# A change to a kernel

A Trainium2 kernel in raw Bass. Each change is traced through the code before it is run; then its result is given, and at the end why.

## The inputs

From the reference program:

~~~python
kernel_name = 'mk_adaln_ffn_d2_seqx_r8_3f1e5d'
~~~

The reference program's inputs, by name, type and shape:

~~~text
x: float32 [64, 32, 512]
itok_B_78_3631: int32 [64]
itok_B_2_6: int32 [64]
L0_cond_log_dt: float32 [32]
L0_cond_C: float32 [32, 64, 2]
L0_cond_log_A_real: float32 [32, 64]
L0_cond_A_imag: float32 [32, 64]
L0_cond_D: float32 [32]
L0_ffn_w1: float32 [1792, 512]
L0_ffn_w1_scale: float32 [14, 4]
L0_ffn_w3: float32 [1792, 512]
L0_ffn_w3_scale: float32 [14, 4]
L0_ffn_w2: float32 [512, 1792]
L0_ffn_w2_scale: float32 [4, 14]
L1_cond_W_gate: float32 [1376, 512]
L1_cond_W_up: float32 [1376, 512]
L1_cond_W_down: float32 [512, 1376]
L1_cond_A_gate: float32 [1, 16, 16, 512]
L1_cond_B_gate: float32 [1, 16, 1376, 16]
L1_cond_A_up: float32 [1, 16, 16, 512]
L1_cond_B_up: float32 [1, 16, 1376, 16]
L1_cond_A_down: float32 [1, 16, 16, 1376]
L1_cond_B_down: float32 [1, 16, 512, 16]
L1_ffn_W: float32 [512, 512]
L1_ffn_b: float32 [512]
~~~

## The kernel

This version passes the check below. Parts that the changes do not touch are left out, as marked.

~~~python
from contextlib import ExitStack
import numpy as np
import concourse.bass as bass
from concourse import mybir
F32 = mybir.dt.float32
F32R = mybir.dt.float32r
BF16 = mybir.dt.bfloat16
I32 = mybir.dt.int32
ALU = mybir.AluOpType
ACT = mybir.ActivationFunctionType
AX = mybir.AxisListType
P = 128
BATCH, HEADS, L = 64, 32, 512
TOK = BATCH * HEADS
KB = L // P
NT = 4
TT = TOK // NT
HPT = HEADS // NT
BPT = BATCH // NT
F0, F1 = 1792, 1376
NF0 = F0 // P
NF1 = -(-F1 // P)
NC0 = NF0 // 2
NC1 = -(-NF1 // 2)
EXP, RANK = 16, 16
GB = P // RANK
NG = BATCH // GB
NSUB = TOK // P
GT = GB * HEADS
NSTATE = 64
NA, NB = 16, 32
KROW = L + P
YD = 3
MAGIC = float(3 << 22)
LN2_HI, LN2_LO = 0.693359375, -2.12194440e-4
LOG2E = 1.4426950408889634
TWO_PI = 6.283185
EPS = 1e-5
def bc(ap, dim, n):
    ap = ap.unsqueeze(dim)
    shape = list(ap.shape)
    shape[dim] = n
    return ap.to_broadcast(shape)
def build(nc, x_t, par, d_row, length, idx, w0, sc0, w1, tab_a, tab_l, tab_bd, wq, bias, rowbase, out):
    with ExitStack() as top:
        scope = [top]
        def sb(name, shape, dt=F32):
            return scope[0].enter_context(nc.sbuf_tensor(name, shape, dt))
        def sem(name):
            return top.enter_context(nc.semaphore(name))
        krev = nc.dram_tensor("krev", (HEADS, KROW), F32, kind="Internal").ap()
        ps_gu = [top.enter_context(nc.psum_tensor(f"ps_gu{i}", [P, 512], F32))[:] for i in range(3)]
        ps_d = top.enter_context(nc.psum_tensor("ps_d", [P, 4, 512], F32))
        ps_t = top.enter_context(nc.psum_tensor("ps_t", [P, 512], F32))
        G_BANK, U_BANK = (0, 2), (1, 0)
# ... lines 56 to 79 left out
        epsb = sb("epsb", [P, 1])
        z = acc[:].rearrange("p k t -> p (k t)").rearrange("p (s n) -> p s n", n=L)
        chain = [0]
        s_chain = sem("s_chain")
        def by_head(t):
            return t[:].rearrange("p k (b h) -> p k b h", h=HEADS)
        def past(eng, s, n):
            if not (isinstance(n, int) and n == 0):
                eng.wait_ge(s, n)
        def mm3(pe, out_ap, st_hi, st_lo, mv_hi, mv_lo, start, stop, skip=False):
            pe.matmul(out_ap, st_hi, mv_hi, start=start, stop=False, skip_group_check=skip)
            pe.matmul(out_ap, st_hi, mv_lo, start=False, stop=False, skip_group_check=skip)
            return pe.matmul(out_ap, st_lo, mv_hi, start=False, stop=stop, skip_group_check=skip)
        s_par, s_drow, s_len, s_ix, s_rb, s_id = (sem(n) for n in ("s_par", "s_drow", "s_len", "s_ix", "s_rb", "s_id"))
        r_row, r_next = sem("r_row"), sem("r_next")
        s_x, s_sc0, s_T = sem("s_x"), sem("s_sc0"), sem("s_T")
        s_grid, s_sin, s_theta, s_sf, s_kp, s_ks, s_kw, s_kz = (sem(n) for n in (
            "s_grid", "s_sin", "s_theta", "s_sf", "s_kp", "s_ks", "s_kw", "s_kz"))
        s_raw0, s_wsc, s_whg, s_wlg, s_whd, s_wld = ([sem(f"{n}{f}") for f in range(2)] for n in (
            "s_raw0_", "s_wsc", "s_whg", "s_wlg", "s_whd", "s_wld"))
        s_conv, s_cmul, s_yhi, s_ylo = sem("s_conv"), sem("s_cmul"), sem("s_yhi"), sem("s_ylo")
# ... lines 101 to 117 left out
        with ExitStack() as layer0:
            scope[0] = layer0
            scale0 = sb("scale0", [P, NF0, 12])
            cmask = sb("cmask", [P, KB, BATCH])
            toep = sb("toep", [P, HPT, L])
            ytmp = sb("ytmp", [P, 2, 2, KB * BATCH])
            w_all = sb("w_all", [P, KB * L])
            par_sb = sb("par_sb", [P, 5, HEADS])
# ... lines 126 to 134 left out
            dm = sb("dm", [1, HEADS, NB])
            onehot = sb("onehot", [1, NA])
            zero = sb("zero", [HEADS, P])
            k_sb = sb("k_sb", [NA, HEADS, NB])
            e2 = sb("e2", [P, 2, HEADS])
            sm = [sb(f"sm{i}", [P, HEADS]) for i in range(16)]
            pin = sb("pin", [P, 9, HEADS])
            pw = sb("pw", [P, 9, HEADS])
            tmp = [sb(f"tmp{i}", [P, 9 * HEADS]) for i in range(4)]
            kint = sb("kint", [P, 9 * HEADS], I32)
            S = sb("S", [P, HEADS, NA])
            S2 = sb("S2", [P, HEADS, NA])
            Fm = sb("Fm", [P, HEADS, NB])
            trig_small = (sb("sin1", [P, HEADS])[:], sb("sin2", [P, HEADS])[:])
            mag = w_all[:, 0:HEADS * (NA + NB)].rearrange("p (h n) -> p h n", h=HEADS)
            theta = toep[:, 0:4].rearrange("p a n -> p (a n)").rearrange("p (h n) -> p h n", n=64)
            trig = toep[:, 4:8].rearrange("p a n -> p (a n)").rearrange("p (h n) -> p h n", n=64)
            rnd = trig
        pk = ps_d[0:NA, 0:2, :].rearrange("a c (h b) -> a (c h) b", b=NB)
        a_hi4, a_lo4, acc4 = by_head(a_hi), by_head(a_lo), by_head(acc)
        conv_bank = (ps_t[:], ps_gu[2])
        acc_tile = [acc4[:, :, :, t * HPT:(t + 1) * HPT] for t in range(NT)]
# ... lines 157 to 186 left out
        CL = NC0 + NC1 - 1
        M1, ML = NC0 * NT, CL * NT
        RL = ML - M1
# ... lines 190 to 200 left out
        def x_tile(a, t, k):
            return a[:, k, :, t * HPT:(t + 1) * HPT]
        def lanes(t):
            return t[:, 0:2].rearrange("p a n -> p (a n)")
        def b_rows(f):
            return lr_raw[:, :, f * 2 * P:(f + 1) * 2 * P]
        def gather(pool, dst, table, group):
            return pool.indirect_dma_start(out=dst, out_offset=None, in_=table,
                                           in_offset=bass.IndirectOffsetOnAxis(ap=group, axis=0))
        with nc.Block() as block:
            @block.sync
            def _(sp):
# ... lines 213 to 221 left out
                with nc.allow_non_contiguous_dma(reason="512 small integers"):
                    for b in range(GB):
                        sp.dma_start(ixr[b * RANK:(b + 1) * RANK, :],
                                     bass.AP(tensor=idx.tensor, offset=b, ap=[[0, RANK], [GB, NG]])).then_inc(s_ix, 16)
                sp.wait_ge(s_grid, 1)
                sp.dma_start(krev[:, L:KROW], zero[:]).then_inc(s_kz, 16)
                sp.wait_ge(s_ks, 1)
                sp.dma_start(krev[:, 0:L].rearrange("h (a b) -> a h b", b=NB), k_sb[:]).then_inc(s_kw, 16)
                sp.wait_ge(s_kw, 16)
                sp.wait_ge(s_kz, 16)
                sp.dma_start(toep[:], bass.AP(tensor=krev.tensor, offset=0,
                                              ap=[[1, P], [KROW, HPT], [1, L]])).then_inc(s_T, 16)
                def weights(c):
                    for f in range(2):
                        sp.wait_ge(s_wlg[f], c)
                        sp.wait_ge(s_wld[f], c)
                        sp.dma_start(raw[:, f].rearrange("p a n -> p (a n)"),
                                     w0[bass.ds(c * 2 + f, 1)].rearrange("a p n -> p (a n)")).then_inc(s_raw0[f], 16)
                weights(1)
                for t in range(1, NT):
                    sp.wait_ge(s_conv, 4 * t)
                    sp.dma_start(toep[:], bass.AP(tensor=krev.tensor, offset=t * HPT * KROW,
                                                  ap=[[1, P], [KROW, HPT], [1, L]])).then_inc(s_T, 16)
                sp.dma_start(w_all[:], wq.rearrange("p k n -> p (k n)")).then_inc(s_wall, 16)
                with sp.Fori(2, NC0) as c:
# ... lines 247 to 274 left out
            def _(pool):
# ... lines 276 to 281 left out
                pool.memset(phase[:, NA:2 * NA], 0.0)
                pool.memset(phase[:, 2 * NA:64], 0.25).then_inc(s_grid, 1)
                pool.iota(lgrid[:, 0:2 * NA], [[0, 2], [-NB, NA]], base=NB * (NA - 1), channel_multiplier=0,
                          allow_small_or_imprecise_dtypes=True)
                pool.iota(lgrid[:, 2 * NA:64], [[-1, NB]], base=NB - 1, channel_multiplier=0,
                          allow_small_or_imprecise_dtypes=True).then_inc(s_grid, 1)
                pool.iota(pos[:], [[P, KB], [0, BATCH]], base=P - 1, channel_multiplier=-1,
                          allow_small_or_imprecise_dtypes=True).then_inc(s_grid, 1)
                pool.memset(lmask[:], 0.5).then_inc(s_grid, 1)
                pool.wait_ge(s_grid, 5)
                lm = lmask[:].rearrange("p (b h) -> p b h", h=HEADS)
                pool.affine_select(out=lm, in_=lm, compare_op=ALU.is_ge, fill=0.0, base=0,
                                   pattern=[[-RANK, GB], [0, HEADS]], channel_multiplier=1).then_inc(s_grid, 1)
                pool.wait_ge(s_grid, 6)
                pool.affine_select(out=lm, in_=lm, compare_op=ALU.is_ge, fill=0.0, base=RANK - 1,
                                   pattern=[[RANK, GB], [0, HEADS]], channel_multiplier=-1).then_inc(s_grid, 1)
                pool.memset(ident_f[:], 0.0).then_inc(s_id, 1)
                pool.wait_ge(s_id, 1)
# ... lines 300 to 318 left out
                def step(t):
                    for g in range(2):
                        gather(pool, lr_raw[:, g], tab_l, rows[:, 2 * t + g:2 * t + g + 1]).then_inc(r_l, 16)
                def lora_down_rows(t):
                    for g in range(2):
                        gather(pool, bd_raw[:, g], tab_bd, rows0[:, 2 * t + g:2 * t + g + 1]).then_inc(r_bd, 16)
# ... lines 325 to 373 left out
            def _(pe):
                pe.wait_ge(s_sf, 4)
                pe.wait_ge(s_grid, 2)
                hb = HEADS // 2
                for c in range(2):
                    pe.matmul(pk[:, c * hb:(c + 1) * hb, :], onehot[:], dm[:, c * hb:(c + 1) * hb, :],
                              start=True, stop=True)
                    for h in range(c * hb, (c + 1) * hb):
                        last = pe.matmul(pk[:, h, :], S[:, h, :], Fm[:, h, :], start=False, stop=True,
                                         skip_group_check=True)
                last.then_inc(s_kp, 1)
                pe.wait_ge(s_x, 16)
                pe.wait_ge(s_id, 2)
                def conv(t):
                    pe.wait_ge(s_T, 16 * (t + 1))
                    for q in range(4):
                        j = 4 * t + q
                        bank = conv_bank[q % 2].rearrange("p (i k b) -> p i k b", i=2, k=KB)
                        if j >= 2:
                            pe.wait_ge(s_cmul, j - 1)
                        if q == 1 and t:
                            pe.wait_ge(s_silu[1], t)
                        for i in range(2):
                            hh = 2 * q + i
                            for d in range(KB):
                                last = pe.matmul(bank[:, i, d:KB, :], toep[:, hh, L - P * (d + 1):L - P * d],
                                                 acc4[:, 0:KB - d, :, t * HPT + hh], start=(d == 0), stop=True,
                                                 skip_group_check=True)
                        last.then_inc(s_conv, 1)
                def chunk(c, first, last_chunk):
                    for t in range(NT):
                        m = c * NT + t
                        if first:
                            conv(t)
                            pe.wait_ge(s_ylo, 4 * (t + 1))
                        for f in range(2):
                            if t == 0:
                                pe.wait_ge(s_wlg[f], c + 1)
                            if not (first and t == 0):
                                pe.wait_ge((s_mul, s_silu)[f][1], m)
                            for k in range(KB):
                                mv = (a_hi4[:, k, :, t * HPT:(t + 1) * HPT], a_lo4[:, k, :, t * HPT:(t + 1) * HPT])
                                last = mm3(pe, ps_gu[G_BANK[f]], gu_hi[:, f, 0, k], gu_lo[:, f, 0, k], *mv,
                                           start=(k == 0), stop=(k == KB - 1))
                            last.then_inc(s_g[f], 1)
                            if f:
                                pe.wait_ge(s_silu[0], m + 1)
                            elif not (first and t == 0):
                                pe.wait_ge(s_mul[0], m)
                            for k in range(KB):
                                mv = (a_hi4[:, k, :, t * HPT:(t + 1) * HPT], a_lo4[:, k, :, t * HPT:(t + 1) * HPT])
                                last = mm3(pe, ps_gu[U_BANK[f]], gu_hi[:, f, 1, k], gu_lo[:, f, 1, k], *mv,
                                           start=(k == 0), stop=(k == KB - 1))
                            last.then_inc(s_u[f], 1)
                        for f in range(2):
                            if t == 0:
                                pe.wait_ge(s_wld[f], c + 1)
                            pe.wait_ge(s_hl[f], m + 1)
                            if f == 0 and not (first and t == 0):
                                pe.wait_ge(s_ev, m)
                            for k in range(KB):
                                last = mm3(pe, ps_d[:, k], dn_hi[:, f, k * P:(k + 1) * P], dn_lo[:, f, k * P:(k + 1) * P],
                                           h_hi[:, f], h_lo[:, f], start=(f == 0), stop=(f == 1), skip=True)
                            last.then_inc(s_d[f], 1)
                chunk(0, True, False)
                with pe.Fori(1, NC0 - 1) as c:
                    chunk(c, False, False)
                chunk(NC0 - 1, False, True)
                def transposes(u, n):
                    pe.wait_ge(c_a[u], n * 16 + 16)
                    past(pe, c_al[u], n)
                    for j in range(2 * KB):
                        last = pe.transpose(a_bank[u][:, j * P:(j + 1) * P], ar_raw[:, u, j * P:(j + 1) * P], ident_f[:])
                    last.then_inc(c_tr[u], 1)
                def pair(i, last_pair):
                    for u in range(2):
# ... lines 450 to 573 left out
                def products(first, end):
                    for s in range(first, end):
                        t = s // 4
                        pe.wait_ge(e_qt, s // 2 + 1)
                        if s >= 2:
                            pe.wait_ge(e_yb, s - 1)
                        for k in range(KB):
                            at = (s % 2) * L + k * P
                            last = pe.matmul(ps_y[s % 2], q_t[:, (s % 4) // 2, t, at:at + P], w_q[:, k],
                                             start=(k == 0), stop=(k == KB - 1))
                        last.then_inc(e_y, 1)
                ahead(0)
                for t in range(NT):
# ... lines 587 to 605 left out
                    for s in range(4):
                        sl = slice(s * P, (s + 1) * P)
                        last = mm3(pe, ps_d[:, s], h_hi[:, 1, sl], h_lo[:, 1, sl], bd_hi[:, s // 2], bd_lo[:, s // 2],
                                   start=False, stop=True, skip=True)
                    last.then_inc(q_bd, 1)
                products(2, 3)
                quantised(2)
# ... lines 613 to 615 left out
                products(4, NSUB)
            @block.scalar
            def _(act):
                act.wait_ge(s_theta, 1)
                act.activation(trig_small[0], sm[3][:], ACT.Sin, scale=TWO_PI).then_inc(s_sin, 1)
                act.activation(trig_small[1], sm[3][:], ACT.Sin, scale=TWO_PI / 2).then_inc(s_sin, 1)
                act.activation(trig, theta, ACT.Sin, scale=TWO_PI).then_inc(s_sin, 1)
                for f in range(2):
                    act.wait_ge(s_wsc[f], 1)
                    act.activation(gu_hi[:, f].rearrange("p a k n -> p (a k n)"),
                                   raw[:, f, 0:2].rearrange("p a n -> p (a n)"), ACT.Copy).then_inc(s_whg[f], 1)
                    act.activation(dn_hi[:, f], raw[:, f, 2], ACT.Copy).then_inc(s_whd[f], 1)
                def chunk(c, first, last_chunk):
                    for t in range(NT):
                        m = c * NT + t
                        if first:
                            for q in range(4):
                                h0 = t * HPT + 2 * q
                                act.wait_ge(s_cmul, 4 * t + q + 1)
                                act.activation(a_hi4[:, :, :, h0:h0 + 2].rearrange("p k b h -> p h k b"),
                                               ytmp[:, q % 2].rearrange("p h (k b) -> p h k b", k=KB), ACT.Copy).then_inc(s_yhi, 1)
                        for f in range(2):
                            act.wait_ge(s_g[f], m + 1)
                            if not (first and t == 0):
                                act.wait_ge(s_hl[f], m)
                            act.activation(s_act[:, f], ps_gu[G_BANK[f]], ACT.Silu).then_inc(s_silu[f], 1)
                            act.wait_ge(s_mul[f], m + 1)
                            if not (first and t == 0):
                                act.wait_ge(s_d[f], m)
                            act.activation(h_hi[:, f], s_act[:, f], ACT.Copy).then_inc(s_hh[f], 1)
                            if t == NT - 1:
                                if last_chunk:
                                    act.wait_ge(s_raw0[f], 16 * (NC0 + 1))
                                else:
                                    act.wait_ge(s_wsc[f], c + 2)
                                act.wait_ge(s_u[f], m + 1)
                                act.activation(gu_hi[:, f].rearrange("p a k n -> p (a k n)"),
                                               raw[:, f, 0:2].rearrange("p a n -> p (a n)"), ACT.Copy).then_inc(s_whg[f], 1)
                        if last_chunk:
                            for k in range(KB):
                                if k < KB - 1:
                                    act.wait_ge(s_evk, (KB - 1) * t + k + 1)
                                else:
                                    act.wait_ge(s_ev, m + 1)
                                act.activation(x_tile(a_hi4, t, k), x_tile(acc4, t, k), ACT.Copy).then_inc(s_x1h, 1)
                        if t == NT - 1:
                            for f in range(2):
                                act.wait_ge(s_d[f], m + 1)
                                act.activation(dn_hi[:, f], raw[:, f, 2], ACT.Copy).then_inc(s_whd[f], 1)
# ... lines 665 to 813 left out
            def _(dve):
                def link(ins):
                    chain[0] += 1
                    ins.then_inc(s_chain, 1)
                    dve.wait_ge(s_chain, chain[0])
                def ts(o, i, a, b, op0, op1=None):
                    link(dve.tensor_scalar(o, i, a, b, op0, op1) if op1 is not None
                         else dve.tensor_scalar(o, i, a, None, op0))
                def tt(o, i, j, op):
                    link(dve.tensor_tensor(o, i, j, op))
                def stt(o, i, s, j, op0, op1):
                    link(dve.scalar_tensor_tensor(out=o, in0=i, scalar=s, in1=j, op0=op0, op1=op1))
                def poly_expm1(p, r):
                    ts(p, r, 1.0 / 5040, None, ALU.mult)
                    for c in (1.0 / 720, 1.0 / 120, 1.0 / 24, 1.0 / 6, 0.5, 1.0):
                        stt(p, p, c, r, ALU.add, ALU.mult)
                def exp32(o, i, n):
                    xc, k, r, p = (t[:, 0:n] for t in tmp)
                    ki = kint[:, 0:n]
                    ts(xc, i, -87.0, 88.0, ALU.max, ALU.min)
                    ts(k, xc, LOG2E, MAGIC, ALU.mult, ALU.add)
                    ts(k, k, MAGIC, None, ALU.subtract)
                    stt(r, k, -LN2_HI, xc, ALU.mult, ALU.add)
                    stt(r, k, -LN2_LO, r, ALU.mult, ALU.add)
                    poly_expm1(p, r)
                    ts(ki, k, 127.0, float(1 << 23), ALU.add, ALU.mult)
                    stt(o, p, 1.0, ki.bitcast(F32), ALU.add, ALU.mult)
                dve.wait_ge(s_par, 16)
                exp32(e2[:].rearrange("p a h -> p (a h)"), par_sb[:, 0:2].rearrange("p a h -> p (a h)"), 2 * HEADS)
                dt, ea = e2[:, 0], e2[:, 1]
                ai_in, c_re, c_im = par_sb[:, 2], par_sb[:, 3], par_sb[:, 4]
                ar, ai, ut, r0, em, y, nr, ni, den, wr, wi, cr, ci, c1, c2, t0 = (t[:] for t in sm)
                stt(ar, ea, -1.0, dt, ALU.mult, ALU.mult)
                tt(ai, ai_in, dt, ALU.mult)
                ts(ut, ai, 0.15915494309189535, None, ALU.mult)
                ts(r0, ut, MAGIC, MAGIC, ALU.add, ALU.subtract)
                tt(r0, ut, r0, ALU.subtract)
                dve.wait_ge(s_grid, 3)
                link(dve.memset(phase[64:P, 2 * NA:64], 0.0))
                tt(theta, bc(r0, 2, 64), bc(lgrid[:], 1, HEADS), ALU.mult)
                tt(theta, theta, bc(phase[:], 1, HEADS), ALU.add)
                ts(rnd, theta, MAGIC, MAGIC, ALU.add, ALU.subtract)
                dve.tensor_tensor(theta, theta, rnd, ALU.subtract).then_inc(s_theta, 1)
                tt(pin[:], bc(ar, 1, 9), bc(pow2[:], 2, HEADS), ALU.mult)
                exp32(pw[:].rearrange("p a h -> p (a h)"), pin[:].rearrange("p a h -> p (a h)"), 9 * HEADS)
                link(dve.memset(mag[:, :, NA - 1:NA], 1.0))
                link(dve.memset(mag[:, :, NA + NB - 1:NA + NB], 1.0))
                for k in range(5):
                    n, e = 1 << k, NA + NB
                    tt(mag[:, :, e - 2 * n:e - n], mag[:, :, e - n:e], bc(pw[:, k], 2, n), ALU.mult)
                for k in range(4):
                    n, e = 1 << k, NA
                    tt(mag[:, :, e - 2 * n:e - n], mag[:, :, e - n:e], bc(pw[:, 5 + k], 2, n), ALU.mult)
                ts(y, ar, -60.0, 1.0 / 64, ALU.max, ALU.mult)
                poly_expm1(em, y)
                for _ in range(6):
                    stt(em, em, 2.0, em, ALU.add, ALU.mult)
                dve.wait_ge(s_sin, 2)
                sn, sh = trig_small[0], trig_small[1]
                tt(t0, sh, sh, ALU.mult)
                ts(t0, t0, 2.0, None, ALU.mult)
                tt(nr, em, t0, ALU.mult)
                tt(nr, em, nr, ALU.subtract)
                tt(nr, nr, t0, ALU.subtract)
                stt(ni, em, 1.0, sn, ALU.add, ALU.mult)
                tt(den, ea, ea, ALU.mult)
                tt(t0, ai_in, ai_in, ALU.mult)
                tt(den, den, t0, ALU.add)
                link(dve.reciprocal(den, den))
                tt(wr, ni, ai_in, ALU.mult)
                tt(t0, nr, ea, ALU.mult)
                tt(wr, wr, t0, ALU.subtract)
                tt(wr, wr, den, ALU.mult)
                tt(wi, ni, ea, ALU.mult)
                tt(t0, nr, ai_in, ALU.mult)
                tt(wi, wi, t0, ALU.add)
                stt(wi, wi, -1.0, den, ALU.mult, ALU.mult)
                tt(cr, c_re, wr, ALU.mult)
                tt(t0, c_im, wi, ALU.mult)
                tt(cr, cr, t0, ALU.subtract)
                tt(ci, c_re, wi, ALU.mult)
                tt(t0, c_im, wr, ALU.mult)
                tt(ci, ci, t0, ALU.add)
                ts(c1[0:64], cr[0:64], 2.0, None, ALU.mult)
                ts(c1[64:P], ci[64:P], -2.0, None, ALU.mult)
                ts(c2[0:64], ci[0:64], -2.0, None, ALU.mult)
                ts(c2[64:P], cr[64:P], -2.0, None, ALU.mult)
                dve.wait_ge(s_sin, 3)
                tt(S[:], bc(c1, 2, NA), trig[:, :, 0:NA], ALU.mult)
                tt(S2[:], bc(c2, 2, NA), trig[:, :, NA:2 * NA], ALU.mult)
                tt(S[:], S[:], S2[:], ALU.add)
                dve.tensor_tensor(S[:], S[:], mag[:, :, 0:NA], ALU.mult).then_inc(s_sf, 1)
                dve.tensor_tensor(Fm[:], trig[:, :, 2 * NA:64], mag[:, :, NA:NA + NB], ALU.mult).then_inc(s_sf, 1)
                dve.wait_ge(s_drow, 16)
                dve.tensor_copy(dm[:, :, NB - 1], drow[:]).then_inc(s_sf, 1)
                dve.memset(onehot[:, NA - 1:NA], 1.0).then_inc(s_sf, 1)
                dve.wait_ge(s_kp, 1)
                dve.tensor_copy(k_sb[:], pk).then_inc(s_ks, 1)
                dve.wait_ge(s_len, 16)
                link(dve.tensor_copy(len_f[:], len_i[:]))
                dve.wait_ge(s_grid, 4)
                link(dve.tensor_tensor(cmask[:], pos[:], bc(len_f[:], 1, KB), ALU.is_lt))
                dve.wait_ge(s_sc0, 16)
                for f in range(2):
                    dve.wait_ge(s_raw0[f], 16)
                    w = raw[:, f].rearrange("p a (k n) -> p (a k) n", n=P)
                    dve.tensor_tensor(w, w, bc(scale0[:, f], 2, P), ALU.mult).then_inc(s_wsc[f], 1)
                for f in range(2):
                    dve.wait_ge(s_whg[f], 1)
# ... lines 923 to 925 left out
                    dve.wait_ge(s_whd[f], 1)
                    dve.tensor_tensor(dn_lo[:, f], raw[:, f, 2], dn_hi[:, f].bitcast(F32), ALU.subtract).then_inc(s_wld[f], 1)
                def low_half(t, q):
                    j = 4 * t + q
                    h0 = t * HPT + 2 * q
                    dve.wait_ge(s_yhi, j + 1)
                    hv = a_hi4[:, :, :, h0:h0 + 2].rearrange("p k b h -> p h k b").bitcast(F32)
                    dve.tensor_tensor(a_lo4[:, :, :, h0:h0 + 2].rearrange("p k b h -> p h k b"),
                                      ytmp[:, q % 2].rearrange("p h (k b) -> p h k b", k=KB), hv, ALU.subtract).then_inc(s_ylo, 1)
                def chunk(c, first, last_chunk):
                    for t in range(NT):
                        m = c * NT + t
                        if first:
                            for q in range(4):
                                dve.wait_ge(s_conv, 4 * t + q + 1)
                                if 4 * t + q >= 2:
                                    dve.wait_ge(s_yhi, 4 * t + q - 1)
                                    dve.wait_ge(s_ylo, 4 * t + q - 1)
                                dve.tensor_tensor(ytmp[:, q % 2], conv_bank[q % 2].rearrange("p (i n) -> p i n", i=2),
                                                  bc(cmask[:].rearrange("p k b -> p (k b)"), 1, 2), ALU.mult).then_inc(s_cmul, 1)
                                if q:
                                    low_half(t, q - 1)
                            low_half(t, 3)
                        for f in range(2):
                            dve.wait_ge(s_u[f], m + 1)
                            dve.wait_ge(s_silu[f], m + 1)
                            dve.tensor_tensor(s_act[:, f], s_act[:, f], ps_gu[U_BANK[f]], ALU.mult).then_inc(s_mul[f], 1)
                            dve.wait_ge(s_hh[f], m + 1)
                            if not (first and t == 0):
                                dve.wait_ge(s_d[f], m)
                            dve.tensor_tensor(h_lo[:, f], s_act[:, f], h_hi[:, f].bitcast(F32), ALU.subtract).then_inc(s_hl[f], 1)
                            if t == NT - 1:
                                dve.wait_ge(s_whg[f], c + 2)
                                dve.tensor_tensor(gu_lo[:, f].rearrange("p a k n -> p (a k n)"),
                                                  raw[:, f, 0:2].rearrange("p a n -> p (a n)"),
                                                  gu_hi[:, f].rearrange("p a k n -> p (a k n)").bitcast(F32),
                                                  ALU.subtract).then_inc(s_wlg[f], 1)
                        if t == 1 and not last_chunk:
                            for f in range(2):
                                dve.wait_ge(s_raw0[f], c * 16 + 32)
                                w = raw[:, f].rearrange("p a (k n) -> p (a k) n", n=P)
                                sc = scale0[:, bass.ds(c * 2 + (2 + f), 1)].rearrange("p a c -> p (a c)")
                                dve.tensor_tensor(w, w, bc(sc, 2, P), ALU.mult).then_inc(s_wsc[f], 1)
                        dve.wait_ge(s_d[1], m + 1)
                        if last_chunk:
                            for k in range(KB + 1):
                                if k < KB:
                                    v = x_tile(acc4, t, k)
                                    dve.tensor_tensor(v, v, ps_d[:, k].rearrange("p (b h) -> p b h", h=HPT),
                                                      ALU.add).then_inc(s_evk if k < KB - 1 else s_ev, 1)
                                if k:
                                    dve.wait_ge(s_x1h, KB * t + k)
                                    dve.tensor_tensor(x_tile(a_lo4, t, k - 1), x_tile(acc4, t, k - 1),
                                                      x_tile(a_hi4, t, k - 1).bitcast(F32), ALU.subtract).then_inc(s_x1l, 1)
                        else:
                            dve.tensor_tensor(acc_tile[t], acc_tile[t],
                                              ps_d[:].rearrange("p k (b h) -> p k b h", h=HPT), ALU.add).then_inc(s_ev, 1)
                        if t == NT - 1:
                            for f in range(2):
                                dve.wait_ge(s_whd[f], c + 2)
                                dve.tensor_tensor(dn_lo[:, f], raw[:, f, 2], dn_hi[:, f].bitcast(F32),
                                                  ALU.subtract).then_inc(s_wld[f], 1)
                dve.wait_ge(s_id, 2)
                dve.tensor_copy(ident_b[:], ident_f[:]).then_inc(s_id, 1)
                chunk(0, True, False)
                dve.wait_ge(s_wall, 16)
                dve.tensor_reduce(wsum[:], w_all[:], AX.X, ALU.add, apply_absolute_value=True).then_inc(s_wsum, 1)
                with dve.Fori(1, NC0 - 1) as c:
                    chunk(c, False, False)
                chunk(NC0 - 1, False, True)
                def split(u, n):
                    dve.wait_ge(c_ah[u], n + 1)
                    dve.tensor_tensor(ar_lo[:, u].rearrange("p k n -> p (k n)"), a_bank[u],
                                      ar_hi[:, u].rearrange("p k n -> p (k n)").bitcast(F32), ALU.subtract).then_inc(c_al[u], 1)
                def pair(i, last_pair):
                    for u in range(2):
# ... lines 1002 to 1016 left out
                def link(ins):
                    chain[0] += 1
                    ins.then_inc(s_chain, 1)
                    dve.wait_ge(s_chain, chain[0])
# ... lines 1021 to 1172 left out
def kernel(**inputs):
# ... lines 1174 to 1176 left out
    def stack2(v):
        return np.concatenate([v, v], axis=0)
# ... lines 1179 to 1189 left out
    def slots(gate, up, down, rows_reversed):
        return np.stack([by_block(gate, rows_reversed), by_block(up, rows_reversed),
                         down.reshape(L, -1, P).transpose(1, 2, 0)], axis=2).reshape(-1, P, 3 * L)
# ... lines 1193 to 1217 left out
    for name, v in lay.items():
        v = np.ascontiguousarray(v)
        arrays["in_" + name] = v
        args.append(nc.dram_tensor("in_" + name, v.shape, mybir.dt.from_np(v.dtype), kind="ExternalInput").ap())
    args.append(nc.dram_tensor("out_0", (BATCH, HEADS, L), F32, kind="ExternalOutput").ap())
# ... lines 1223 to 1226 left out
~~~

## The check

Each version is built for the chip and then run in the instruction-level simulator with its race detector on. The run must end, and the outputs must be finite and agree with the reference within bounds. A version can fail by a data race, a semaphore race, a deadlock, NaN or inf, wrong values, a read of memory that it has not written, or a refusal by the build. The simulator fills memory that was never written with NaN and refuses most reads of bytes that still belong to an earlier tile. The race detector takes semaphore waits and drains, with what follows from them, as order. Queue order serves between TensorE's matmuls and transposes, except in the row-tile case below; on another engine it does not order a compute instruction's write after an earlier compute instruction's read, whatever the distance. It also counts as data races, when nothing orders them, two engines on one PSUM bank and 32-partition quadrant, reads included; two matmuls from different row tiles of one tiling mode into one bank and quadrant; and two Pool instructions in which different Q7 cores both read or both write the same 16 partitions, the cores being counted from each operand's start partition. A wait on an engine's compute instruction covers its earlier compute instructions. Most reads of SBUF or PSUM bytes last written under another tensor's name are refused, padding included.

## Change 1, to the kernel above

~~~diff
--- before.py
+++ after.py
@@ -80,6 +80,7 @@
         epsb = sb("epsb", [P, 1])
         z = acc[:].rearrange("p k t -> p (k t)").rearrange("p (s n) -> p s n", n=L)
         chain = [0]
+        pool_chain = [0]
         s_chain = sem("s_chain")
         def by_head(t):
             return t[:].rearrange("p k (b h) -> p k b h", h=HEADS)
@@ -93,8 +94,10 @@
         s_par, s_drow, s_len, s_ix, s_rb, s_id = (sem(n) for n in ("s_par", "s_drow", "s_len", "s_ix", "s_rb", "s_id"))
         r_row, r_next = sem("r_row"), sem("r_next")
         s_x, s_sc0, s_T = sem("s_x"), sem("s_sc0"), sem("s_T")
-        s_grid, s_sin, s_theta, s_sf, s_kp, s_ks, s_kw, s_kz = (sem(n) for n in (
-            "s_grid", "s_sin", "s_theta", "s_sf", "s_kp", "s_ks", "s_kw", "s_kz"))
+        s_grid, s_sin, s_theta, s_sf, s_kp, s_ks, s_kz = (sem(n) for n in (
+            "s_grid", "s_sin", "s_theta", "s_sf", "s_kp", "s_ks", "s_kz"))
+        s_kw = [sem(f"s_kw{i}") for i in range(2)]
+        s_step, s_pw, s_mag, s_coef, s_plink, s_T0 = (sem(n) for n in ("s_step", "s_pw", "s_mag", "s_coef", "s_plink", "s_T0"))
         s_raw0, s_wsc, s_whg, s_wlg, s_whd, s_wld = ([sem(f"{n}{f}") for f in range(2)] for n in (
             "s_raw0_", "s_wsc", "s_whg", "s_wlg", "s_whd", "s_wld"))
         s_conv, s_cmul, s_yhi, s_ylo = sem("s_conv"), sem("s_cmul"), sem("s_yhi"), sem("s_ylo")
@@ -225,12 +228,16 @@
                                      bass.AP(tensor=idx.tensor, offset=b, ap=[[0, RANK], [GB, NG]])).then_inc(s_ix, 16)
                 sp.wait_ge(s_grid, 1)
                 sp.dma_start(krev[:, L:KROW], zero[:]).then_inc(s_kz, 16)
-                sp.wait_ge(s_ks, 1)
-                sp.dma_start(krev[:, 0:L].rearrange("h (a b) -> a h b", b=NB), k_sb[:]).then_inc(s_kw, 16)
-                sp.wait_ge(s_kw, 16)
-                sp.wait_ge(s_kz, 16)
-                sp.dma_start(toep[:], bass.AP(tensor=krev.tensor, offset=0,
-                                              ap=[[1, P], [KROW, HPT], [1, L]])).then_inc(s_T, 16)
+                for i, hs in enumerate((slice(0, HPT), slice(HPT, HEADS))):
+                    sp.wait_ge(s_ks, i + 1)
+                    sp.dma_start(krev[hs, 0:L].rearrange("h (a b) -> a h b", b=NB), k_sb[:, hs]).then_inc(s_kw[i], 16)
+                    if i == 0:
+                        sp.wait_ge(s_kw[0], 16)
+                        sp.wait_ge(s_kz, 16)
+                        for n in range(2):
+                            sp.dma_start(toep[:, n * (HPT // 2):(n + 1) * (HPT // 2)],
+                                         bass.AP(tensor=krev.tensor, offset=n * (HPT // 2) * KROW,
+                                                 ap=[[1, P], [KROW, HPT // 2], [1, L]])).then_inc((s_T0, s_T)[n], 16)
                 def weights(c):
                     for f in range(2):
                         sp.wait_ge(s_wlg[f], c)
@@ -238,6 +245,7 @@
                         sp.dma_start(raw[:, f].rearrange("p a n -> p (a n)"),
                                      w0[bass.ds(c * 2 + f, 1)].rearrange("a p n -> p (a n)")).then_inc(s_raw0[f], 16)
                 weights(1)
+                sp.wait_ge(s_kw[1], 16)
                 for t in range(1, NT):
                     sp.wait_ge(s_conv, 4 * t)
                     sp.dma_start(toep[:], bass.AP(tensor=krev.tensor, offset=t * HPT * KROW,
@@ -287,6 +295,66 @@
                           allow_small_or_imprecise_dtypes=True).then_inc(s_grid, 1)
                 pool.iota(pos[:], [[P, KB], [0, BATCH]], base=P - 1, channel_multiplier=-1,
                           allow_small_or_imprecise_dtypes=True).then_inc(s_grid, 1)
+                def link(ins):
+                    pool_chain[0] += 1
+                    ins.then_inc(s_plink, 1)
+                    pool.wait_ge(s_plink, pool_chain[0])
+                def ts(o, i, a, b, op0, op1=None):
+                    link(pool.tensor_scalar(o, i, a, b, op0, op1) if op1 is not None
+                         else pool.tensor_scalar(o, i, a, None, op0))
+                def tt(o, i, j, op):
+                    link(pool.tensor_tensor(o, i, j, op))
+                def stt(o, i, s, j, op0, op1):
+                    link(pool.scalar_tensor_tensor(out=o, in0=i, scalar=s, in1=j, op0=op0, op1=op1))
+                def poly_expm1(p, r):
+                    ts(p, r, 1.0 / 5040, None, ALU.mult)
+                    for c in (1.0 / 720, 1.0 / 120, 1.0 / 24, 1.0 / 6, 0.5, 1.0):
+                        stt(p, p, c, r, ALU.add, ALU.mult)
+                dt, ea = e2[:, 0], e2[:, 1]
+                ai_in, c_re, c_im = par_sb[:, 2], par_sb[:, 3], par_sb[:, 4]
+                ar, ai, ut, r0, em, y, nr, ni, den, wr, wi, cr, ci, c1, c2, t0 = (t[:] for t in sm)
+                pool.wait_ge(s_par, 16)
+                pool.wait_ge(s_step, 1)
+                ts(y, ar, -60.0, 1.0 / 64, ALU.max, ALU.mult)
+                poly_expm1(em, y)
+                for _ in range(6):
+                    stt(em, em, 2.0, em, ALU.add, ALU.mult)
+                pool.wait_ge(s_sin, 2)
+                sn, sh = trig_small[0], trig_small[1]
+                tt(t0, sh, sh, ALU.mult)
+                ts(t0, t0, 2.0, None, ALU.mult)
+                tt(nr, em, t0, ALU.mult)
+                tt(nr, em, nr, ALU.subtract)
+                tt(nr, nr, t0, ALU.subtract)
+                stt(ni, em, 1.0, sn, ALU.add, ALU.mult)
+                tt(den, ea, ea, ALU.mult)
+                tt(t0, ai_in, ai_in, ALU.mult)
+                tt(den, den, t0, ALU.add)
+                link(pool.reciprocal(den, den))
+                tt(wr, ni, ai_in, ALU.mult)
+                tt(t0, nr, ea, ALU.mult)
+                tt(wr, wr, t0, ALU.subtract)
+                tt(wr, wr, den, ALU.mult)
+                tt(wi, ni, ea, ALU.mult)
+                tt(t0, nr, ai_in, ALU.mult)
+                tt(wi, wi, t0, ALU.add)
+                stt(wi, wi, -1.0, den, ALU.mult, ALU.mult)
+                tt(cr, c_re, wr, ALU.mult)
+                tt(t0, c_im, wi, ALU.mult)
+                tt(cr, cr, t0, ALU.subtract)
+                tt(ci, c_re, wi, ALU.mult)
+                tt(t0, c_im, wr, ALU.mult)
+                tt(ci, ci, t0, ALU.add)
+                ts(c1[0:64], cr[0:64], 2.0, None, ALU.mult)
+                ts(c1[64:P], ci[64:P], -2.0, None, ALU.mult)
+                ts(c2[0:64], ci[0:64], -2.0, None, ALU.mult)
+                pool.tensor_scalar(c2[64:P], cr[64:P], -2.0, 0.0, ALU.mult, ALU.add).then_inc(s_coef, 1)
+                link(pool.memset(mag[:, :, NA - 1:NA], 1.0))
+                pool.wait_ge(s_pw, 1)
+                for k in range(4):
+                    n, e = 1 << k, NA
+                    tt(mag[:, :, e - 2 * n:e - n], mag[:, :, e - n:e], bc(pw[:, 5 + k], 2, n), ALU.mult)
+                pool.sem_inc(s_mag, 1)
                 pool.memset(lmask[:], 0.5).then_inc(s_grid, 1)
                 pool.wait_ge(s_grid, 5)
                 lm = lmask[:].rearrange("p (b h) -> p b h", h=HEADS)
@@ -381,12 +449,16 @@
                     for h in range(c * hb, (c + 1) * hb):
                         last = pe.matmul(pk[:, h, :], S[:, h, :], Fm[:, h, :], start=False, stop=True,
                                          skip_group_check=True)
-                last.then_inc(s_kp, 1)
+                        if h in (HPT - 1, HEADS - 1):
+                            last.then_inc(s_kp, 1)
                 pe.wait_ge(s_x, 16)
                 pe.wait_ge(s_id, 2)
                 def conv(t):
-                    pe.wait_ge(s_T, 16 * (t + 1))
+                    if t:
+                        pe.wait_ge(s_T, 16 * (t + 1))
                     for q in range(4):
+                        if t == 0 and q % 2 == 0:
+                            pe.wait_ge((s_T0, s_T)[q // 2], 16)
                         j = 4 * t + q
                         bank = conv_bank[q % 2].rearrange("p (i k b) -> p i k b", i=2, k=KB)
                         if j >= 2:
@@ -404,7 +476,6 @@
                     for t in range(NT):
                         m = c * NT + t
                         if first:
-                            conv(t)
                             pe.wait_ge(s_ylo, 4 * (t + 1))
                         for f in range(2):
                             if t == 0:
@@ -425,6 +496,8 @@
                                 last = mm3(pe, ps_gu[U_BANK[f]], gu_hi[:, f, 1, k], gu_lo[:, f, 1, k], *mv,
                                            start=(k == 0), stop=(k == KB - 1))
                             last.then_inc(s_u[f], 1)
+                        if first and t + 1 < NT:
+                            conv(t + 1)
                         for f in range(2):
                             if t == 0:
                                 pe.wait_ge(s_wld[f], c + 1)
@@ -435,6 +508,7 @@
                                 last = mm3(pe, ps_d[:, k], dn_hi[:, f, k * P:(k + 1) * P], dn_lo[:, f, k * P:(k + 1) * P],
                                            h_hi[:, f], h_lo[:, f], start=(f == 0), stop=(f == 1), skip=True)
                             last.then_inc(s_d[f], 1)
+                conv(0)
                 chunk(0, True, False)
                 with pe.Fori(1, NC0 - 1) as c:
                     chunk(c, False, False)
@@ -616,24 +690,29 @@
                 products(4, NSUB)
             @block.scalar
             def _(act):
-                act.wait_ge(s_theta, 1)
+                act.wait_ge(s_step, 1)
                 act.activation(trig_small[0], sm[3][:], ACT.Sin, scale=TWO_PI).then_inc(s_sin, 1)
                 act.activation(trig_small[1], sm[3][:], ACT.Sin, scale=TWO_PI / 2).then_inc(s_sin, 1)
+                act.wait_ge(s_theta, 1)
                 act.activation(trig, theta, ACT.Sin, scale=TWO_PI).then_inc(s_sin, 1)
+                for i, hs in enumerate((slice(0, HPT), slice(HPT, HEADS))):
+                    act.wait_ge(s_kp, i + 1)
+                    act.activation(k_sb[:, hs], pk[:, hs], ACT.Copy).then_inc(s_ks, 1)
                 for f in range(2):
                     act.wait_ge(s_wsc[f], 1)
                     act.activation(gu_hi[:, f].rearrange("p a k n -> p (a k n)"),
                                    raw[:, f, 0:2].rearrange("p a n -> p (a n)"), ACT.Copy).then_inc(s_whg[f], 1)
                     act.activation(dn_hi[:, f], raw[:, f, 2], ACT.Copy).then_inc(s_whd[f], 1)
+                def conv_high(t):
+                    for q in range(4):
+                        h0 = t * HPT + 2 * q
+                        act.wait_ge(s_cmul, 4 * t + q + 1)
+                        act.activation(a_hi4[:, :, :, h0:h0 + 2].rearrange("p k b h -> p h k b"),
+                                       ytmp[:, q % 2].rearrange("p h (k b) -> p h k b", k=KB), ACT.Copy).then_inc(s_yhi, 1)
+                conv_high(0)
                 def chunk(c, first, last_chunk):
                     for t in range(NT):
                         m = c * NT + t
-                        if first:
-                            for q in range(4):
-                                h0 = t * HPT + 2 * q
-                                act.wait_ge(s_cmul, 4 * t + q + 1)
-                                act.activation(a_hi4[:, :, :, h0:h0 + 2].rearrange("p k b h -> p h k b"),
-                                               ytmp[:, q % 2].rearrange("p h (k b) -> p h k b", k=KB), ACT.Copy).then_inc(s_yhi, 1)
                         for f in range(2):
                             act.wait_ge(s_g[f], m + 1)
                             if not (first and t == 0):
@@ -651,6 +730,8 @@
                                 act.wait_ge(s_u[f], m + 1)
                                 act.activation(gu_hi[:, f].rearrange("p a k n -> p (a k n)"),
                                                raw[:, f, 0:2].rearrange("p a n -> p (a n)"), ACT.Copy).then_inc(s_whg[f], 1)
+                        if first and t + 1 < NT:
+                            conv_high(t + 1)
                         if last_chunk:
                             for k in range(KB):
                                 if k < KB - 1:
@@ -848,6 +929,7 @@
                 ts(ut, ai, 0.15915494309189535, None, ALU.mult)
                 ts(r0, ut, MAGIC, MAGIC, ALU.add, ALU.subtract)
                 tt(r0, ut, r0, ALU.subtract)
+                dve.sem_inc(s_step, 1)
                 dve.wait_ge(s_grid, 3)
                 link(dve.memset(phase[64:P, 2 * NA:64], 0.0))
                 tt(theta, bc(r0, 2, 64), bc(lgrid[:], 1, HEADS), ALU.mult)
@@ -856,59 +938,22 @@
                 dve.tensor_tensor(theta, theta, rnd, ALU.subtract).then_inc(s_theta, 1)
                 tt(pin[:], bc(ar, 1, 9), bc(pow2[:], 2, HEADS), ALU.mult)
                 exp32(pw[:].rearrange("p a h -> p (a h)"), pin[:].rearrange("p a h -> p (a h)"), 9 * HEADS)
-                link(dve.memset(mag[:, :, NA - 1:NA], 1.0))
+                dve.sem_inc(s_pw, 1)
+                dve.wait_ge(s_sin, 3)
+                dve.wait_ge(s_coef, 1)
+                tt(S[:], bc(c1, 2, NA), trig[:, :, 0:NA], ALU.mult)
+                tt(S2[:], bc(c2, 2, NA), trig[:, :, NA:2 * NA], ALU.mult)
+                tt(S[:], S[:], S2[:], ALU.add)
                 link(dve.memset(mag[:, :, NA + NB - 1:NA + NB], 1.0))
                 for k in range(5):
                     n, e = 1 << k, NA + NB
                     tt(mag[:, :, e - 2 * n:e - n], mag[:, :, e - n:e], bc(pw[:, k], 2, n), ALU.mult)
-                for k in range(4):
-                    n, e = 1 << k, NA
-                    tt(mag[:, :, e - 2 * n:e - n], mag[:, :, e - n:e], bc(pw[:, 5 + k], 2, n), ALU.mult)
-                ts(y, ar, -60.0, 1.0 / 64, ALU.max, ALU.mult)
-                poly_expm1(em, y)
-                for _ in range(6):
-                    stt(em, em, 2.0, em, ALU.add, ALU.mult)
-                dve.wait_ge(s_sin, 2)
-                sn, sh = trig_small[0], trig_small[1]
-                tt(t0, sh, sh, ALU.mult)
-                ts(t0, t0, 2.0, None, ALU.mult)
-                tt(nr, em, t0, ALU.mult)
-                tt(nr, em, nr, ALU.subtract)
-                tt(nr, nr, t0, ALU.subtract)
-                stt(ni, em, 1.0, sn, ALU.add, ALU.mult)
-                tt(den, ea, ea, ALU.mult)
-                tt(t0, ai_in, ai_in, ALU.mult)
-                tt(den, den, t0, ALU.add)
-                link(dve.reciprocal(den, den))
-                tt(wr, ni, ai_in, ALU.mult)
-                tt(t0, nr, ea, ALU.mult)
-                tt(wr, wr, t0, ALU.subtract)
-                tt(wr, wr, den, ALU.mult)
-                tt(wi, ni, ea, ALU.mult)
-                tt(t0, nr, ai_in, ALU.mult)
-                tt(wi, wi, t0, ALU.add)
-                stt(wi, wi, -1.0, den, ALU.mult, ALU.mult)
-                tt(cr, c_re, wr, ALU.mult)
-                tt(t0, c_im, wi, ALU.mult)
-                tt(cr, cr, t0, ALU.subtract)
-                tt(ci, c_re, wi, ALU.mult)
-                tt(t0, c_im, wr, ALU.mult)
-                tt(ci, ci, t0, ALU.add)
-                ts(c1[0:64], cr[0:64], 2.0, None, ALU.mult)
-                ts(c1[64:P], ci[64:P], -2.0, None, ALU.mult)
-                ts(c2[0:64], ci[0:64], -2.0, None, ALU.mult)
-                ts(c2[64:P], cr[64:P], -2.0, None, ALU.mult)
-                dve.wait_ge(s_sin, 3)
-                tt(S[:], bc(c1, 2, NA), trig[:, :, 0:NA], ALU.mult)
-                tt(S2[:], bc(c2, 2, NA), trig[:, :, NA:2 * NA], ALU.mult)
-                tt(S[:], S[:], S2[:], ALU.add)
+                dve.tensor_tensor(Fm[:], trig[:, :, 2 * NA:64], mag[:, :, NA:NA + NB], ALU.mult).then_inc(s_sf, 1)
+                dve.wait_ge(s_mag, 1)
                 dve.tensor_tensor(S[:], S[:], mag[:, :, 0:NA], ALU.mult).then_inc(s_sf, 1)
-                dve.tensor_tensor(Fm[:], trig[:, :, 2 * NA:64], mag[:, :, NA:NA + NB], ALU.mult).then_inc(s_sf, 1)
                 dve.wait_ge(s_drow, 16)
                 dve.tensor_copy(dm[:, :, NB - 1], drow[:]).then_inc(s_sf, 1)
                 dve.memset(onehot[:, NA - 1:NA], 1.0).then_inc(s_sf, 1)
-                dve.wait_ge(s_kp, 1)
-                dve.tensor_copy(k_sb[:], pk).then_inc(s_ks, 1)
                 dve.wait_ge(s_len, 16)
                 link(dve.tensor_copy(len_f[:], len_i[:]))
                 dve.wait_ge(s_grid, 4)
@@ -932,20 +977,20 @@
                     hv = a_hi4[:, :, :, h0:h0 + 2].rearrange("p k b h -> p h k b").bitcast(F32)
                     dve.tensor_tensor(a_lo4[:, :, :, h0:h0 + 2].rearrange("p k b h -> p h k b"),
                                       ytmp[:, q % 2].rearrange("p h (k b) -> p h k b", k=KB), hv, ALU.subtract).then_inc(s_ylo, 1)
+                def masked(t):
+                    for q in range(4):
+                        dve.wait_ge(s_conv, 4 * t + q + 1)
+                        if 4 * t + q >= 2:
+                            dve.wait_ge(s_yhi, 4 * t + q - 1)
+                            dve.wait_ge(s_ylo, 4 * t + q - 1)
+                        dve.tensor_tensor(ytmp[:, q % 2], conv_bank[q % 2].rearrange("p (i n) -> p i n", i=2),
+                                          bc(cmask[:].rearrange("p k b -> p (k b)"), 1, 2), ALU.mult).then_inc(s_cmul, 1)
+                        if q:
+                            low_half(t, q - 1)
+                    low_half(t, 3)
                 def chunk(c, first, last_chunk):
                     for t in range(NT):
                         m = c * NT + t
-                        if first:
-                            for q in range(4):
-                                dve.wait_ge(s_conv, 4 * t + q + 1)
-                                if 4 * t + q >= 2:
-                                    dve.wait_ge(s_yhi, 4 * t + q - 1)
-                                    dve.wait_ge(s_ylo, 4 * t + q - 1)
-                                dve.tensor_tensor(ytmp[:, q % 2], conv_bank[q % 2].rearrange("p (i n) -> p i n", i=2),
-                                                  bc(cmask[:].rearrange("p k b -> p (k b)"), 1, 2), ALU.mult).then_inc(s_cmul, 1)
-                                if q:
-                                    low_half(t, q - 1)
-                            low_half(t, 3)
                         for f in range(2):
                             dve.wait_ge(s_u[f], m + 1)
                             dve.wait_ge(s_silu[f], m + 1)
@@ -960,6 +1005,8 @@
                                                   raw[:, f, 0:2].rearrange("p a n -> p (a n)"),
                                                   gu_hi[:, f].rearrange("p a k n -> p (a k n)").bitcast(F32),
                                                   ALU.subtract).then_inc(s_wlg[f], 1)
+                        if first and t + 1 < NT:
+                            masked(t + 1)
                         if t == 1 and not last_chunk:
                             for f in range(2):
                                 dve.wait_ge(s_raw0[f], c * 16 + 32)
@@ -987,6 +1034,7 @@
                                                   ALU.subtract).then_inc(s_wld[f], 1)
                 dve.wait_ge(s_id, 2)
                 dve.tensor_copy(ident_b[:], ident_f[:]).then_inc(s_id, 1)
+                masked(0)
                 chunk(0, True, False)
                 dve.wait_ge(s_wall, 16)
                 dve.tensor_reduce(wsum[:], w_all[:], AX.X, ALU.add, apply_absolute_value=True).then_inc(s_wsum, 1)
~~~

### Trace

1. Hunks in order.
- `pool_chain` counter is added.
- `s_kw` becomes a list of two; `s_step`, `s_pw`, `s_mag`, `s_coef`, `s_plink`, `s_T0` are new.
- SP: the `krev` store splits into heads 0:8 and 8:32. The first `toep` load splits into two halves of 4 heads, on `s_T0` and `s_T`.
- SP: `sp.wait_ge(s_kw[1], 16)` before the later `toep` loads.
- Pool: the coefficient chain on `sm`, `mag` columns 0:16, and increments of `s_coef` and `s_mag`.
- PE: `s_kp` is incremented at heads 7 and 31. `conv(0)` waits per half, and `conv(t + 1)` moves between up and down matmuls.
- ACT: two waits for the sines, two copies of `pk` (banks 0 and 1 of `ps_d`) to `k_sb`, and `conv_high`.
- DVE: loses the coefficients and the `pk` copy; gains `s_step`, `s_pw`, a wait on `s_coef` and on `s_mag`, and `masked`.

2. Semaphores of the prologue. DVE runs `tt(r0, ut, r0, ALU.subtract)` through `link`, which waits for completion, then `dve.sem_inc(s_step, 1)`. So the increment on the sequencer follows finished data: `sm[3]` (r0) and `ar` are complete. `s_pw` likewise follows the last linked op of `exp32`. `s_mag` follows the last linked `tt` on Pool. The Trainium skill's PSUM page warns that a trailing sequencer instruction is no completion signal by itself; here the wait in `link` supplies the completion.

3. Do Pool and DVE clash on `sm`? After `s_step`, DVE reads r0 and ar, and Pool reads ar and writes y, em, nr and later slots, t0 included. DVE touches c1 and c2 only after `dve.wait_ge(s_coef, 1)`. `e2` and `par_sb` are only read by then. ACT writes the small sines, and Pool waits `s_sin` 2 before reading them. Closed.

4. `mag` is a view of `w_all`. Pool writes columns 0:16, DVE columns 16:48, so bytes are disjoint. DVE's read of columns 0:16 follows `dve.wait_ge(s_mag, 1)`. `pool.wait_ge(s_pw, 1)` stands before the reads of `pw`. The later DMA into `w_all` follows `s_conv`, hence PE, hence `s_sf` 4. Closed.

5. Pool operands are all SBUF fp32, so the no-PSUM rule is kept. The ops at start partition 64 sit between linked ops, except the last: `pool.tensor_scalar(c2[64:P], ...)` has only `s_coef`, followed by `memset` of `mag`. Those touch different tensors, so no shared bytes result; the memset's link then covers both. Whether the builder takes each op on Pool, the Trainium skill does not say.

6. Prologue deadlock question: ACT needs `s_step`, which DVE gives before any wait on Pool. Pool needs `s_sin` 2, then `s_pw`. DVE needs `s_grid` 3, given by Pool ahead of its chain, then `s_sin` 3 and `s_coef`. No cycle.

7. Now `pk`. It is `ps_d[0:NA, 0:2, :].rearrange("a c (h b) -> a (c h) b", b=NB)`: NB = 32, so one 512-element bank holds 16 heads. Heads 0..15 are bank 0, heads 16..31 bank 1, all on partitions 0..15, which is quadrant 0. HPT = 32/4 = 8. `hb` = 16.

8. PE order: c = 0 seeds heads 0:16 in bank 0, then h = 0, 1, ..., 7. At h = 7, `if h in (HPT - 1, HEADS - 1): last.then_inc(s_kp, 1)` takes `s_kp` to 1. PE goes straight on with h = 8, 9, ..., 15, each writing `pk[:, h, :]`, still bank 0, quadrant 0. Then c = 1 writes bank 1, and h = 31 takes `s_kp` to 2.

9. ACT with i = 0: `act.wait_ge(s_kp, 1)`, then `act.activation(k_sb[:, hs], pk[:, hs], ACT.Copy)` with hs = 0:8, a read of bank 0, quadrant 0. What orders this read after the writes of heads 8..15? The wait covers head 7 and earlier only. What orders those writes after the read? PE waits on nothing between head 7 and head 15. The columns are disjoint (0:256 against 256:512), yet the Trainium skill's PSUM page says collisions go by bank and quadrant whatever the address, a read against a TensorE write included. The check counts this pair too. Nothing closes it: an unordered bank conflict.

10. Could another semaphore close it by implication? ACT's earlier waits are `s_step`, `s_theta`, both given by DVE before PE starts. None comes from a PE instruction after head 7. For i = 1 the wait is `s_kp` 2, which covers all matmuls, so heads 8:32 read safely; only the first copy is exposed.

11. `krev` and `toep`. The store of heads 0:8 follows `s_ks` 1, and both halves of the load follow `s_kw[0]` 16 and `s_kz` 16. `toep[:, 0:4]` held theta and `toep[:, 4:8]` trig; their readers finished before `s_sf` 4. Heads 0..7 suffice for the loads: offsets 0 and 4*KROW, 4 rows each. Later loads follow `s_kw[1]`. `s_T`: 16 after the second half, 32 after t = 1, matching `16 * (t + 1)`. Closed.

12. `conv(t + 1)` moved. For t = 0 it runs `conv(1)`: q = 0 writes `ps_t`, with j = 4 needing `s_cmul` 3, met by `masked(0)`. q = 1 writes `ps_gu[2]`, waiting `s_silu[1]` 1, the silu of m = 0, which ACT gives from its f loop. `masked(1)` on DVE follows its own f loop, whose `s_hh` needs come from ACT before `conv_high(1)`. The next gate matmul into bank 2 follows `s_ylo` 8. A middle trip `conv(2)` needs `s_silu[1]` 2, and the last, `conv(3)`, needs 3; both are given. With t = 3 no conv is issued. No deadlock.

13. Does `conv(t + 1)` read columns of `acc` that the eviction writes? It reads heads (t+1)*8 onward, eviction writes tile t. Disjoint. `toep` for t+1 is loaded after `s_conv` 4*(t+1). Clean.

14. Weighing: the prologue moves, loads and pipelining close. The read of `pk[:, 0:8]` beside matmuls of heads 8..15 in bank 0 stays unordered on every run, and occurs early, before any value could be compared. The forecast is a PSUM bank conflict between ACT and PE. Remaining doubt lies in the builder's view of Pool ops.

Verdict before the run: it fails with a data race (chance of passing: 4 in 100).

### Result

The version was refused by the build.

~~~text
ValueError: I-223: Engine Pool is invalid for TensorScalarPtr instruction. Must be DVE. A scalar_tensor_tensor runs only on the Vector engine (DVE), and the compiler refuses the program. Use nc.vector.scalar_tensor_tensor
  line 282, in build: @block.gpsimd
  line 319, in _: poly_expm1(em, y)
  line 312, in poly_expm1: stt(p, p, c, r, ALU.add, ALU.mult)
  line 308, in stt: link(pool.scalar_tensor_tensor(out=o, in0=i, scalar=s, in1=j, op0=op0, op1=op1))
~~~

## Trying a fix

The message refuses `pool.scalar_tensor_tensor`, reached from `poly_expm1(em, y)`: the form runs only on DVE. The change moved the DVE helper `stt` to Pool. A repair that stays on Pool can split it into linked `ts` and `tt` with a scratch operand, since `stt(em, em, 2.0, em, ...)` multiplies by the old `em`. `t0` is dead at every `stt` call, so mending the helper cures all of them. The same slip stands at `pool.reciprocal`, which Pool lacks; `den` needs only `ea` and `ai_in`, so DVE can finish it before `s_step`. Two races wait behind: step 10's bank 0 read, cured by raising `s_kp` at head 15, and the unlinked `c2[64:P]`, whose core 0 writes partitions 64 to 79 that core 4 writes in the `mag` memset.

~~~diff
--- before.py
+++ after.py
@@ -306,5 +306,6 @@
                     link(pool.tensor_tensor(o, i, j, op))
                 def stt(o, i, s, j, op0, op1):
-                    link(pool.scalar_tensor_tensor(out=o, in0=i, scalar=s, in1=j, op0=op0, op1=op1))
+                    ts(t0, i, s, None, op0)
+                    tt(o, t0, j, op1)
                 def poly_expm1(p, r):
                     ts(p, r, 1.0 / 5040, None, ALU.mult)
@@ -328,8 +329,4 @@
                 tt(nr, nr, t0, ALU.subtract)
                 stt(ni, em, 1.0, sn, ALU.add, ALU.mult)
-                tt(den, ea, ea, ALU.mult)
-                tt(t0, ai_in, ai_in, ALU.mult)
-                tt(den, den, t0, ALU.add)
-                link(pool.reciprocal(den, den))
                 tt(wr, ni, ai_in, ALU.mult)
                 tt(t0, nr, ea, ALU.mult)
@@ -350,4 +347,5 @@
                 ts(c2[0:64], ci[0:64], -2.0, None, ALU.mult)
                 pool.tensor_scalar(c2[64:P], cr[64:P], -2.0, 0.0, ALU.mult, ALU.add).then_inc(s_coef, 1)
+                pool.wait_ge(s_coef, 1)
                 link(pool.memset(mag[:, :, NA - 1:NA], 1.0))
                 pool.wait_ge(s_pw, 1)
@@ -450,5 +448,5 @@
                         last = pe.matmul(pk[:, h, :], S[:, h, :], Fm[:, h, :], start=False, stop=True,
                                          skip_group_check=True)
-                        if h in (HPT - 1, HEADS - 1):
+                        if h in (hb - 1, HEADS - 1):
                             last.then_inc(s_kp, 1)
                 pe.wait_ge(s_x, 16)
@@ -930,4 +928,8 @@
                 ts(r0, ut, MAGIC, MAGIC, ALU.add, ALU.subtract)
                 tt(r0, ut, r0, ALU.subtract)
+                tt(den, ea, ea, ALU.mult)
+                tt(t0, ai_in, ai_in, ALU.mult)
+                tt(den, den, t0, ALU.add)
+                link(dve.reciprocal(den, den))
                 dve.sem_inc(s_step, 1)
                 dve.wait_ge(s_grid, 3)
~~~

Pool now computes with `tensor_scalar` and `tensor_tensor` alone. DVE's linked `den` and its use of `t0` end before `s_step`, so Pool reads finished data and reuses `t0` safely. ACT's first copy reads bank 0 while PE writes bank 1, and its second follows `s_kp` 2. The wait on `s_coef` closes no cycle. What remains is a refusal of another Pool form or a race in left-out lines. Chance of passing: 77 in 100.

The patched version passed the check.

The run confirms that the build takes the split form and that the whole patch passes, though not on a chip, where it was not run. It cures the fault. It gives up part of the move, `den` and its reciprocal returning to DVE ahead of `s_step`, and the first copy's overlap with heads 8 to 15. No run tested the `reciprocal`, `hb - 1` or `s_coef` hunk alone, so the statement that Pool lacks `reciprocal` is not borne out by any message. The forecast's "alone" is false: `pool.memset` of `mag` stays in the chain.

## Why change 1 failed

The rule that decides the case comes from the build's message: a fused scalar and tensor operation may be issued from the Vector engine only. It is a rule about the instruction, so no wait or change of order could satisfy it.

The same formulas stand in the passing kernel, where `stt` calls `dve.scalar_tensor_tensor`. The engine protected them.

On a chip. The build refuses this version, so no program exists and nothing reaches a chip.

The trace in hindsight. Step 5 reached the place and left open whether the builder takes each op on Pool. It never quoted `pool.scalar_tensor_tensor`, a new engine for an instruction that the passing code, as far as it is printed, issues only from `dve`. Step 14 then ranked a race above a refusal that comes before any run.

Step 5 also closed the end of the chain wrongly. By the check's rule, `c2[64:P]` is written by cores 0 to 3, counted from partition 64, and the unwaited `memset` of `mag` writes the same partitions by cores 4 to 7. Different tensors do not excuse that. No run showed this likely race by itself; the patched version has `pool.wait_ge(s_coef, 1)` between the two.

Steps 7 to 9 stand when recounted: heads 0 to 15 share bank 0, and ACT may read after head 7. No run showed this conflict either. The patched version lacks it, since the first `s_kp` comes at head 15, the last write to bank 0.

To carry over. When a block moves to another engine, list each distinct instruction it issues and check that the new engine may issue it, before tracing order. On Pool, also compare the start partitions of any two instructions that no wait separates.
